# First pair's row maxima taken from on-chip q and k, and the second pair's projections moved into the setup phase

A Trainium2 kernel in raw Bass, reviewed for correctness before it was run.

## The reference

~~~python
import numpy as np
import jax
import jax.numpy as jnp
def _softmax(x, axis=-1):
    return jax.nn.softmax(x, axis=axis)
def _gelu(x):
    return jax.nn.gelu(x, approximate=True)
def _silu(x):
    return jax.nn.silu(x)
def _sigmoid(x):
    return jax.nn.sigmoid(x)
def _layernorm(x, axis=-1, eps=1e-05):
    m = jnp.mean(x, axis=axis, keepdims=True)
    v = jnp.var(x, axis=axis, keepdims=True)
    return (x - m) / jnp.sqrt(v + eps)
def _scatter_add(tgt, idx, src, axis=0):
    return tgt.at[idx].add(src)
def _segment_sum(src, seg, n):
    return jax.ops.segment_sum(src, seg, n)
kernel_name = 'mk_xattn_seq_d1_seqx_r4_48f312'
def setup_inputs(seed: int=0):
    np.random.seed(seed)
    _w = jnp.asarray
    def _rec_inputs():
        import jax
        import jax.numpy as jnp
        _rk = jax.random.key(seed)
        x = -0.0002928 + 1 * jax.random.normal(jax.random.fold_in(_rk, 1), (32, 256, 256), jnp.float32)
        _lenS = 256 - jax.random.randint(jax.random.fold_in(_rk, 7), (32,), 0, max(1, 256 // 4) + 1, jnp.int32)
        _lenS2 = 77 - jax.random.randint(jax.random.fold_in(_rk, 8), (32,), 0, max(1, 77 // 4) + 1, jnp.int32)
        _ctx_1024P = jax.random.normal(jax.random.fold_in(_rk, 11), (32, 16, 256), jnp.float32)
        _ctx_1024c = jax.random.dirichlet(jax.random.fold_in(_rk, 511), 0.3 * jnp.ones((16,), jnp.float32), (32, 77))
        _ctx_1024t = jnp.einsum('bsk,bkd->bsd', _ctx_1024c, _ctx_1024P)
        _ctx_1024t = _ctx_1024t * jax.lax.rsqrt(jnp.mean(jnp.square(_ctx_1024t)) + 1e-12) * 0.953939
        ctx_1024 = -1.39393e-06 + 0.999914 * (_ctx_1024t + 0.3 * jax.random.normal(jax.random.fold_in(_rk, 611), (32, 77, 256), jnp.float32))
        _validS = jnp.arange(256)[None, :] < _lenS[:, None]
        _validS2 = jnp.arange(77)[None, :] < _lenS2[:, None]
        _causal = jnp.tril(jnp.ones((256, 256), dtype=bool))
        mask_BxSxS2_bk0 = jnp.logical_not(jnp.broadcast_to(_validS2[:, None, :], (32, 256, 77)))
        return (x, ctx_1024, mask_BxSxS2_bk0)
    x, ctx_1024, mask_BxSxS2_bk0 = _rec_inputs()
    def _L0_xattn_setup():
        import jax, jax.numpy as jnp
        import numpy as np
        EPS = 1e-05
        def layer_norm(x, w, b):
            mu = jnp.mean(x, axis=-1, keepdims=True)
            var = jnp.var(x, axis=-1, keepdims=True)
            return (x - mu) * jax.lax.rsqrt(var + EPS) * w + b
        key = jax.random.key(seed)
        ks = jax.random.split(key, 12)
        B, N, M, C = (2, 512, 512, 256)
        H = 16
        hid = 4 * C
        s = lambda d: 1.0 / np.sqrt(d)
        return {'x': jax.random.normal(ks[0], (B, N, C), jnp.float32), 'context': jax.random.normal(ks[1], (B, M, C), jnp.float32), 'xa_mask': jax.random.bernoulli(ks[2], 0.1, (B, N, M)), 'qn_w': jnp.ones((C,), jnp.float32), 'qn_b': jnp.zeros((C,), jnp.float32), 'cn_w': jnp.ones((C,), jnp.float32), 'cn_b': jnp.zeros((C,), jnp.float32), 'n2_w': jnp.ones((C,), jnp.float32), 'n2_b': jnp.zeros((C,), jnp.float32), 'q_w': jax.random.normal(ks[3], (C, C), jnp.float32) * s(C), 'kv_w': jax.random.normal(ks[4], (C, 2 * C), jnp.float32) * s(C), 'proj_w': jax.random.normal(ks[5], (C, C), jnp.float32) * s(C), 'proj_b': jnp.zeros((C,), jnp.float32), 'fc1_w': jax.random.normal(ks[6], (C, hid), jnp.float32) * s(C), 'fc1_b': jnp.zeros((hid,), jnp.float32), 'fc2_w': jax.random.normal(ks[7], (hid, C), jnp.float32) * s(hid), 'fc2_b': jnp.zeros((C,), jnp.float32)}
    _L0_xattn_all = _L0_xattn_setup()
    _L0_xattn_in = {k: v for k, v in _L0_xattn_all.items() if k in ('qn_w', 'qn_b', 'cn_w', 'cn_b', 'n2_w', 'n2_b', 'q_w', 'kv_w', 'proj_w', 'proj_b', 'fc1_w', 'fc1_b', 'fc2_w', 'fc2_b')}
    del _L0_xattn_all
    return {'x': x, 'ctx_1024': ctx_1024, 'mask_BxSxS2_bk0': mask_BxSxS2_bk0, 'L0_xattn_qn_w': _L0_xattn_in['qn_w'], 'L0_xattn_qn_b': _L0_xattn_in['qn_b'], 'L0_xattn_cn_w': _L0_xattn_in['cn_w'], 'L0_xattn_cn_b': _L0_xattn_in['cn_b'], 'L0_xattn_n2_w': _L0_xattn_in['n2_w'], 'L0_xattn_n2_b': _L0_xattn_in['n2_b'], 'L0_xattn_q_w': _L0_xattn_in['q_w'], 'L0_xattn_kv_w': _L0_xattn_in['kv_w'], 'L0_xattn_proj_w': _L0_xattn_in['proj_w'], 'L0_xattn_proj_b': _L0_xattn_in['proj_b'], 'L0_xattn_fc1_w': _L0_xattn_in['fc1_w'], 'L0_xattn_fc1_b': _L0_xattn_in['fc1_b'], 'L0_xattn_fc2_w': _L0_xattn_in['fc2_w'], 'L0_xattn_fc2_b': _L0_xattn_in['fc2_b']}
def reference(x, ctx_1024, mask_BxSxS2_bk0, L0_xattn_qn_w, L0_xattn_qn_b, L0_xattn_cn_w, L0_xattn_cn_b, L0_xattn_n2_w, L0_xattn_n2_b, L0_xattn_q_w, L0_xattn_kv_w, L0_xattn_proj_w, L0_xattn_proj_b, L0_xattn_fc1_w, L0_xattn_fc1_b, L0_xattn_fc2_w, L0_xattn_fc2_b):
    import jax
    import jax.numpy as jnp
    def _L0_xattn_ref(x, context, xa_mask, qn_w, qn_b, cn_w, cn_b, n2_w, n2_b, q_w, kv_w, proj_w, proj_b, fc1_w, fc1_b, fc2_w, fc2_b):
        import jax, jax.numpy as jnp
        import numpy as np
        EPS = 1e-05
        def layer_norm(x, w, b):
            mu = jnp.mean(x, axis=-1, keepdims=True)
            var = jnp.var(x, axis=-1, keepdims=True)
            return (x - mu) * jax.lax.rsqrt(var + EPS) * w + b
        B, N, C = x.shape
        M = context.shape[1]
        H = 16
        D = C // H
        scale = D ** (-0.5)
        xq = layer_norm(x, qn_w, qn_b)
        ctx = layer_norm(context, cn_w, cn_b)
        q = (xq @ q_w).reshape(B, N, H, D)
        kv = (ctx @ kv_w).reshape(B, M, 2, H, D)
        k, v = (kv[:, :, 0], kv[:, :, 1])
        attn = jnp.einsum('bnhd,bmhd->bhnm', q, k) * scale
        neg = -jnp.finfo(attn.dtype).max
        attn = jnp.where(xa_mask[:, None, :, :], neg, attn)
        attn = jax.nn.softmax(attn, axis=-1)
        out = jnp.einsum('bhnm,bmhd->bnhd', attn, v).reshape(B, N, C)
        out = out @ proj_w + proj_b
        x = x + out
        h = layer_norm(x, n2_w, n2_b)
        h = jax.nn.gelu(h @ fc1_w + fc1_b, approximate=False) @ fc2_w + fc2_b
        return x + h
    x = _L0_xattn_ref(x, ctx_1024, mask_BxSxS2_bk0, L0_xattn_qn_w, L0_xattn_qn_b, L0_xattn_cn_w, L0_xattn_cn_b, L0_xattn_n2_w, L0_xattn_n2_b, L0_xattn_q_w, L0_xattn_kv_w, L0_xattn_proj_w, L0_xattn_proj_b, L0_xattn_fc1_w, L0_xattn_fc1_b, L0_xattn_fc2_w, L0_xattn_fc2_b)
    return x
_drawn_inputs = setup_inputs
def setup_inputs(seed=0):
    import zlib
    import numpy as np
    out = dict(_drawn_inputs(seed))
    spreads = {'L0_xattn_qn_w': (1.0, 0.2),
     'L0_xattn_qn_b': (0.0, 0.38),
     'L0_xattn_cn_w': (1.0, 0.2),
     'L0_xattn_cn_b': (0.0, 0.1),
     'L0_xattn_n2_w': (1.0, 0.2),
     'L0_xattn_n2_b': (0.0, 0.1),
     'L0_xattn_proj_b': (0.0, 0.1),
     'L0_xattn_fc1_b': (0.0, 0.1),
     'L0_xattn_fc2_b': (0.0, 0.1)}
    factors = {}
    for name, (base, spread) in spreads.items():
        noise = np.random.default_rng([zlib.crc32(name.encode()), seed]).standard_normal(out[name].shape)
        drawn = base * np.exp(spread * noise) if base else spread * noise
        out[name] = jnp.asarray(drawn.astype(out[name].dtype))
    for name, factor in factors.items():
        out[name] = (out[name] * factor).astype(out[name].dtype)
    return out
~~~

## The kernel before

This version passed the check below.

Parts that the change does not touch are left out, as marked.

~~~python
import concourse.bass as bass
from concourse import mybir
from contextlib import ExitStack
def xattn_block(nc, x, ctx, maskT, qn_w, qn_b, cn_w, cn_b, n2_w, n2_b, q_w, kv_w, proj_w, proj_b,
                fc1_w, fc1_b, fc2_w, fc2_b, out):
    F32 = mybir.dt.float32
    F32R = mybir.dt.float32r
    ALU = mybir.AluOpType
    ACT = mybir.ActivationFunctionType
    X = mybir.AxisListType.X
    B, N, C = x.shape
    M = ctx.shape[1]
    HID = fc1_w.shape[1]
    H, D = 16, 16
    P = 128
    EPS = 1e-5
    SCALE = float(D) ** -0.5
    BIG = float(2 ** 100)
    FLOOR = -float(2 ** 98)
    GONE = -float(2 ** 99)
    NB = 2
    PAIRS = B // NB
    TT = NB * N // P
    TB = N // P
    KC = C // P
    HC = HID // P
    G = H * D // P
    TN = TT * P
    MX = M + 1
    QROWS = 3 * D
    SHIFT = M + QROWS
    ALIVE = SHIFT + 1
    SROWS = ALIVE + 1
    RG = 6
    RROWS = QROWS + M
    RBANKS = TT * RG // 2
    QUADS = H // 4
    PB = NB * H // 2
    E = 2 * D
    NSLOT = 3
    es = ExitStack()
    with es:
        def sb(name, shape, dt=F32):
            return es.enter_context(nc.sbuf_tensor(name, shape, dt))
        def sem(name):
            return es.enter_context(nc.semaphore(name))
# ... lines 47 to 52 left out
        bias = sb("bias", [P, 2 * G + HC])
        bv = sb("bv", [MX, C])
        projb = sb("projb", [P, C])
        fc2b = sb("fc2b", [P, C])
        ident = sb("ident", [P, P])
        neg_half = sb("neg_half", [P, TT + NB])
        eps = sb("eps", [P, TT + NB])
        carrier = sb("carrier", [P, 1])
        warm = sb("warm", [P, 1])
        xa = sb("xa", [P, TT, C])
        xin = [sb(f"xin{k}", [P, TT, C]) for k in range(2)]
        cn = sb("cn", [M, NB, C])
        mask_u8 = sb("mask_u8", [M, NB, N], maskT.dtype)
        stats = sb("stats", [P, TT + NB, 6])
        moms = sb("moms", [P, TT + NB, 2])
        rstd = sb("rstd", [P, TT + NB])
        stats2 = sb("stats2", [P, TT, 6])
        moms2 = sb("moms2", [P, TT, 2])
        rstd2 = sb("rstd2", [P, TT])
# ... lines 72 to 76 left out
        with ExitStack() as before_o:
            q_hi, q_lo = (before_o.enter_context(nc.sbuf_tensor(n, [P, G, TN], F32R)) for n in ("q_hi", "q_lo"))
        oT_hi = [sb(f"oT_hi{b}", [P, G, N], F32R) for b in range(NB)]
        oT_lo = [sb(f"oT_lo{b}", [P, G, N], F32R) for b in range(NB)]
        k_hi, k_lo = sb("k_hi", [P, G, NB, MX], F32R), sb("k_lo", [P, G, NB, MX], F32R)
        QM = sb("QM", [SROWS, H, TN], F32R)
        KM = sb("KM", [SROWS, H, NB, MX], F32R)
        KR = sb("KR", [RROWS, H, NB, MX], F32R)
        V = sb("V", [MX, NB, H, E])
        shift = sb("shift", [P, H + 1, TT])
        shiftT = cT_lo[0:(H + 1) * TT].rearrange("p k n -> p (k n)")[:, 0:P]
        QR = sb("QR", [RROWS, RG, TN], F32R)
        probs = sb("probs", [MX, NSLOT, 4, N])
        o_inv = sb("o_inv", [P, 2, G * N // 32, 1])
        g_f = [sb(f"g_f{k}", [P, TN]) for k in range(2)]
        o_mix, oT = g_f
        with ExitStack() as before_g:
            def raw(name, k, n):
                return before_g.enter_context(nc.sbuf_tensor(name, [P, k, n], F32))
            raw_w1, raw_w2 = raw("raw_w1", KC, HID), raw("raw_w2", HC, C)
            raw_q, raw_kv, raw_p = raw("raw_q", KC, C), raw("raw_kv", KC, 2 * C), raw("raw_p", G, C)
            pat_m, pat_r = raw("pat_m", 1, MX), raw("pat_r", 1, MX)
# ... lines 99 to 101 left out
            vec_rows = before_g.enter_context(nc.sbuf_tensor("vec_rows", [6 * KC + HC, P], F32))
        g_hi, g_lo = sb("g_hi", [P, HC, TN], F32R), sb("g_lo", [P, HC, TN], F32R)
        qd = nc.dram_tensor("qd", [2, H * D, TN], F32, kind="Internal").ap()
        kd = nc.dram_tensor("kd", [2, H * D, NB * MX], F32, kind="Internal").ap()
        sd = nc.dram_tensor("sd", [(H + 1) * TT, P], F32, kind="Internal").ap()
        ST = [es.enter_context(nc.psum_tensor(f"ST{k}", [P, 512], F32)) for k in range(2)]
        F = [es.enter_context(nc.psum_tensor(f"F{k}", [P, 512], F32)) for k in range(2)]
        A = [es.enter_context(nc.psum_tensor(f"A{k}", [P, 512], F32)) for k in range(4)]
        cT_cols = A[2][:, 0:KC * NB * MX].rearrange("p (k n) -> p k n", k=KC)
        k_cols = A[2][:, 0:G * NB * MX].rearrange("p (g n) -> p g n", g=G)
        XT = (A[3], A[1])
        Q = (A[3], F[1])
        VP = A[2]
        RB = (ST[0], ST[1], A[0], A[3])
        PROJ = (A[1], A[2])
        HT = (A[3], A[0])
        SHT = A[1]
        FC1 = (F[0], F[1], A[3], A[0])
        LAST = (A[1], A[2], ST[0], ST[1])
        def max_bank(r):
            return RB[r % 4] if r < 8 else ST[r % 2]
        consts = sem("consts")
# ... lines 124 to 127 left out
        rows_loaded = sem("rows_loaded")
        vecs_mm = sem("vecs_mm")
        vecs_done = sem("vecs_done")
        bv_in_done = sem("bv_in_done")
        bias_mm = sem("bias_mm")
        w_hi_done = sem("w_hi_done")
        setup_done = sem("setup_done")
        setup2_done = sem("setup2_done")
        pat_done = sem("pat_done")
        xa_loaded = sem("xa_loaded")
        xin_loaded = sem("xin_loaded")
        ctx_loaded = sem("ctx_loaded")
        mask_loaded = sem("mask_loaded")
        mask_max = sem("mask_max")
        mask_qk = sem("mask_qk")
        stats_done = sem("stats_done")
        moms_done = sem("moms_done")
        rstd_step = sem("rstd_step")
        xn_done = sem("xn_done")
# ... lines 147 to 200 left out
        QM_LOADS, QR_LOADS, K_STORES, Q_STORES = 6 * 16, 6 * 16, 2 * 16, 4 * 16
        MASK_PARTS = 4
        def least(n):
            return max(n, 0) if isinstance(n, int) else n
        def mlp_weight_part(n):
# ... lines 206 to 209 left out
            return w2_hi[:, k], w2_lo[:, k], raw_w2[:, k], None
        def pairs_of(eng, body):
            body(0, 0, False, True, True)
            body(1, 1, True, True, True)
# ... lines 214 to 217 left out
            body(PAIRS - 1, 1, True, False, False)
        def gather_k_for_maxima(eng, j):
            eng.wait_ge(k_stored, K_STORES * (j + 1))
            for_max = KR[M:RROWS].bitcast(F32).rearrange("p h b m -> p h (b m)")
            per_head = kd[0].rearrange("(h d) n -> d h n", d=D)
            for a in range(3):
                eng.dma_start(for_max[a * D:(a + 1) * D, a:H - 1:3], per_head[:, a:H - 1:3]).then_inc(qr_loaded, 16)
            eng.dma_start(for_max[2 * D:, H - 1:H], per_head[:, H - 1:H]).then_inc(qr_loaded, 16)
        def gather_k_for_scores(eng, j):
            eng.wait_ge(s_mm, PB * j)
            for a, part in enumerate((0, 0, 1)):
                eng.dma_start(KM[M + a:SHIFT:3].bitcast(F32).rearrange("p h b m -> p h (b m)"),
                              kd[part].rearrange("(h d) n -> d h n", d=D)).then_inc(qm_loaded, 16)
        def spread_shift(eng, j):
            eng.wait_ge(shiftT_done, j + 1)
            eng.dma_start(sd, shiftT.bitcast(F32)).then_inc(shift_stored, 16)
            eng.wait_ge(shift_stored, 16 * (j + 1))
            eng.dma_start(QM[SHIFT:ALIVE].bitcast(F32).rearrange("o h (t p) -> o (h t) p", p=P),
                          sd[0:H * TT].unsqueeze(0)).then_inc(shift_loaded, 16)
            eng.dma_start(QM[ALIVE:SROWS].bitcast(F32).rearrange("o h (t p) -> o h t p", p=P),
                          sd[H * TT:].unsqueeze(0).unsqueeze(0).to_broadcast([1, H, TT, P])).then_inc(shift_loaded, 16)
        block = es.enter_context(nc.Block())
        @block.sync
        def _(sp):
            def x_rows(j):
                return x.rearrange("b (t p) c -> p (b t) c", p=P)[:, bass.ts(j, TT), :]
            def load_xa(j):
                if not isinstance(j, int):
                    sp.wait_ge(consts, CONSTS)
                sp.wait_ge(xT_mm, KC * j)
                sp.dma_start(xa[:], x_rows(j)).then_inc(xa_loaded, 16)
            def load_xin(j, par):
                if not isinstance(j, int):
                    sp.wait_ge(consts, CONSTS)
                sp.wait_ge(y_stored, least(32 * (j - 1)))
                sp.dma_start(xin[par][:], x_rows(j)).then_inc(xin_loaded, 16)
            def load_ctx(j):
                if not isinstance(j, int):
                    sp.wait_ge(consts, CONSTS)
                sp.wait_ge(cT_mm, j)
                sp.dma_start(cn[:], ctx.rearrange("b m c -> m b c")[:, bass.ts(j, NB), :]).then_inc(ctx_loaded, 16)
            def load_mask(j):
                if not isinstance(j, int):
                    sp.wait_ge(consts, CONSTS)
                sp.wait_ge(mask_qk, MASK_PARTS * j)
                sp.dma_start(mask_u8[:], maskT.rearrange("b m n -> m b n")[:, bass.ts(j, NB), :]).then_inc(mask_loaded, 16)
            def store_k(j):
                sp.wait_ge(k_lo_done, G * (j + 1))
                for part, src in enumerate((k_hi, k_lo)):
                    sp.dma_start(kd[part].rearrange("(g p) n -> p g n", p=P),
                                 src[:].bitcast(F32).rearrange("p g b m -> p g (b m)")).then_inc(k_stored, 16)
            def store_q(j, g):
                for part, src, done in ((0, q_hi, q_hi_done), (1, q_lo, q_lo_done)):
                    sp.wait_ge(done, G * j + g + 1)
                    sp.dma_start(qd[part, g * P:(g + 1) * P], src[:, g].bitcast(F32)).then_inc(q_stored, 16)
            def gather_q_for_maxima(j):
                sp.wait_ge(q_stored, Q_STORES * (j + 1))
                sp.dma_start(QR[M:RROWS, 0:RG - 1].bitcast(F32),
                             qd[0, 0:(RG - 1) * QROWS].rearrange("(g r) n -> r g n", r=QROWS)).then_inc(qr_loaded, 16)
                sp.dma_start(QR[M:RROWS, RG - 1].bitcast(F32), qd[0, H * D - QROWS:]).then_inc(qr_loaded, 16)
            def gather_q_for_scores(j):
                sp.wait_ge(s_mm, PB * j)
                for a, part in enumerate((0, 1, 0)):
                    sp.dma_start(QM[M + a:SHIFT:3].bitcast(F32),
                                 qd[part].rearrange("(h d) n -> d h n", d=D)).then_inc(qm_loaded, 16)
            def store(j, par, half):
                sp.wait_ge(consts, CONSTS)
                sp.wait_ge(y_done, 2 * j + half + 1)
                dst = out.rearrange("b (t p) c -> p (b t) c", p=P)
                sp.dma_start(dst[:, bass.ds(j * TT + half * 2, 2), :], xin[par][:, 2 * half:2 * half + 2]).then_inc(y_stored, 16)
            load_ctx(0)
            load_xa(0)
            for dst, src in ((raw_kv, kv_w), (raw_q, q_w)):
                sp.dma_start(dst[:], src.rearrange("(k p) n -> p k n", p=P)).then_inc(qkv_loaded, 16)
            load_mask(0)
            for dst, src in ((raw_w1, fc1_w), (raw_w2, fc2_w)):
                sp.dma_start(dst[:], src.rearrange("(k p) n -> p k n", p=P)).then_inc(mlp_loaded, 16)
            for qq in range(2):
                for i in range(4):
                    rows = slice(32 * i + 16 * qq, 32 * i + 16 * qq + 16)
                    sp.dma_start(raw_p[rows], proj_w.rearrange("(q g i d) c -> q i d g c", q=2, g=G, i=4)[qq, i]).then_inc(pw_loaded, 16)
            load_ctx(1)
            load_xa(1)
            store_k(0)
            store_q(0, 0)
            store_q(0, 1)
            gather_q_for_maxima(0)
            gather_k_for_scores(sp, 0)
            gather_q_for_scores(0)
            load_mask(1)
            load_xin(0, 0)
            def body(j, par, mlp, prep, ahead):
                if ahead:
                    load_ctx(j + 2)
                    load_xa(j + 2)
                if prep:
                    store_k(j + 1)
                    store_q(j + 1, 0)
                    gather_k_for_maxima(sp, j + 1)
                    store_q(j + 1, 1)
                    gather_q_for_maxima(j + 1)
                    gather_k_for_scores(sp, j + 1)
                    gather_q_for_scores(j + 1)
                if mlp:
                    store(j - 1, 1 - par, 0)
                if ahead:
                    load_mask(j + 2)
                if mlp:
                    store(j - 1, 1 - par, 1)
                if prep:
                    spread_shift(sp, j + 1)
                    load_xin(j + 1, 1 - par)
            pairs_of(sp, body)
            for t in range(TT):
                sp.wait_ge(y_done, 2 * (PAIRS - 1) + t + 1)
                sp.dma_start(out.rearrange("b (t p) c -> p (b t) c", p=P)[:, (PAIRS - 1) * TT + t:(PAIRS - 1) * TT + t + 1, :],
                             xin[1][:, t:t + 1]).then_inc(y_stored, 16)
            sp.wait_ge(y_stored, 32 * (PAIRS - 1) + 16 * TT)
        @block.gpsimd
        def _(pool):
            pool.memset(ident[:], 0.0).then_inc(consts, 1)
            pool.memset(pat_m[:], 0.0).then_inc(consts, 1)
            pool.memset(pat_r[:], 0.0).then_inc(consts, 1)
            pool.memset(count[:], 1.0).then_inc(consts, 1)
            pool.memset(neg_half[:], -0.5).then_inc(consts, 1)
            pool.memset(eps[:], EPS).then_inc(consts, 1)
            pool.memset(moms[:], 1.0).then_inc(consts, 1)
            pool.memset(k_hi[:].bitcast(F32), 0.0).then_inc(consts, 1)
            pool.memset(k_lo[:].bitcast(F32), 0.0).then_inc(consts, 1)
            pool.memset(V[:], 1.0).then_inc(consts, 1)
            pool.wait_ge(consts, 10)
            pool.affine_select(out=ident[:], in_=ident[:], compare_op=ALU.not_equal, fill=1.0, base=0,
                               pattern=[[-1, P]], channel_multiplier=1).then_inc(consts, 1)
            pool.affine_select(out=pat_m[:, 0, 0:M], in_=pat_m[:, 0, 0:M], compare_op=ALU.not_equal, fill=-BIG, base=0,
                               pattern=[[-1, M]], channel_multiplier=1).then_inc(consts, 1)
            pool.affine_select(out=pat_r[:, 0, 0:M], in_=pat_r[:, 0, 0:M], compare_op=ALU.not_equal, fill=-BIG, base=0,
                               pattern=[[-1, M]], channel_multiplier=1).then_inc(consts, 1)
            pool.affine_select(out=V[:].rearrange("p b h e -> p (b h e)"), in_=V[:].rearrange("p b h e -> p (b h e)"),
                               compare_op=ALU.not_equal, fill=float(M), base=-M,
                               pattern=[[0, NB * H * E]], channel_multiplier=1).then_inc(consts, 1)
            pool.memset(count[:, :, M:MX], float(M)).then_inc(consts, 1)
            pool.affine_select(out=pat_m[:, 0, M:MX], in_=pat_m[:, 0, M:MX], compare_op=ALU.not_equal, fill=-BIG, base=-ALIVE,
                               pattern=[[0, 1]], channel_multiplier=1).then_inc(consts, 1)
            pool.wait_ge(consts, 16)
            pool.affine_select(out=pat_m[:, 0, 0:M], in_=pat_m[:, 0, 0:M], compare_op=ALU.not_equal, fill=1.0, base=-SHIFT,
                               pattern=[[0, M]], channel_multiplier=1).then_inc(consts, 1)
            pool.wait_ge(consts, CONSTS)
            def rstd_x(j):
                pool.wait_ge(xn_done, TT * j)
                pool.wait_ge(cn_done, NB * j)
                pool.wait_ge(moms_done, (TT + NB) * (j + 1))
                pool.tensor_tensor(rstd[:], moms[:, :, 1], eps[:], ALU.add).then_inc(rstd_step, 1)
                pool.wait_ge(rstd_step, 2 * j + 1)
                pool.tensor_tensor(rstd[:], rstd[:], neg_half[:], ALU.pow).then_inc(rstd_step, 1)
# ... lines 372 to 413 left out
        def _(act):
# ... lines 415 to 440 left out
            def q_high(j, g):
                act.wait_ge(q_mm, G * j + g + 1)
                act.wait_ge(q_stored, Q_STORES * j)
                act.activation(q_hi[:, g], Q[g][:], ACT.Identity, bias=bias[:, g:g + 1]).then_inc(q_hi_done, 1)
            def shift_rows(j):
                act.wait_ge(shiftT_mm, j + 1)
                act.wait_ge(shift_stored, 16 * j)
                act.activation(shiftT, SHT[0:(H + 1) * TT, 0:P], ACT.Copy).then_inc(shiftT_done, 1)
            def exp(j, p):
                quad = p // 2
# ... lines 451 to 454 left out
            def high_o(j, b, nxt):
                act.wait_ge(q_stored, Q_STORES * nxt)
                act.wait_ge(oT_done, NB * j + b + 1)
                act.wait_ge(proj_mm, least(NB * (j - 1) + b + 1))
                act.activation(oT_hi[b][:].rearrange("p g n -> p (g n)"), oT[:], ACT.Copy).then_inc(o_hi_done, 1)
            def mask_for_maxima(j):
                act.wait_ge(mask_loaded, 16 * (j + 1))
                act.wait_ge(r_mm, RBANKS * j)
                act.activation(QR[0:M], mask_u8[:].rearrange("p b n -> p (b n)").unsqueeze(1).to_broadcast([M, RG, TN]),
                               ACT.Copy).then_inc(mask_max, 1)
            def mask_for_scores(j):
                act.wait_ge(mask_loaded, 16 * (j + 1))
                act.wait_ge(s_mm, PB * j)
# ... lines 468 to 480 left out
                if k < HC - 2:
                    act.activation(g_hi[:, k], FC1[k % 4][:], ACT.Gelu, bias=b1).then_inc(g_hi_done, 1)
            act.activation(KM[:].rearrange("p h b m -> p (h b) m"), pat_m[0:SROWS].to_broadcast([SROWS, H * NB, MX]),
                           ACT.Copy).then_inc(pat_done, 1)
            mask_for_maxima(0)
            act.wait_ge(setup_done, 2 + 1)
            k_high(0)
            q_high(0, 0)
            q_high(0, 1)
            act.wait_ge(pat_done, 2)
            gather_k_for_maxima(act, 0)
            proj_weight_high()
            for n in range(8):
                mlp_weight_high(n)
            mask_for_scores(0)
            shift_rows(0)
            spread_shift(act, 0)
            def body(j, par, mlp, prep, ahead):
                for p in range(PB):
                    exp(j, p)
                    if prep and p == 3:
                        k_high(j + 1)
                    if prep and p == 5:
                        q_high(j + 1, 0)
                    if prep and p == 9:
                        q_high(j + 1, 1)
                high_o(j, 0, j + 2 if prep else j + 1)
                if prep:
                    mask_for_maxima(j + 1)
                high_o(j, 1, j + 2 if prep else j + 1)
                if prep:
                    mask_for_scores(j + 1)
                hT_high(j, 0)
                hT_high(j, 1)
# ... lines 515 to 527 left out
        def _(dve):
            def low(dst, src, hi):
                return dve.tensor_tensor(dst, src, hi.bitcast(F32), ALU.subtract)
            def ln_stats(j):
# ... lines 532 to 545 left out
            def normalise_ctx(j):
                dve.wait_ge(rstd_step, 2 * (j + 1))
                for b in range(NB):
                    dve.tensor_scalar(cn[:, b], cn[:, b], moms[0:M, TT + b, 0:1], rstd[0:M, TT + b:TT + b + 1],
                                      ALU.subtract, ALU.mult).then_inc(cn_done, 1)
            def normalise_x(j):
                dve.wait_ge(rstd_step, 2 * (j + 1))
# ... lines 553 to 614 left out
            def add_x(j, par, half):
                dve.wait_ge(proj_mm, 2 * j + half + 1)
                dve.wait_ge(xb_done, j + 1)
                rows = xin[par][:, 2 * half:2 * half + 2]
                dve.tensor_tensor(rows, PROJ[half][:].rearrange("p (t c) -> p t c", c=C), rows, ALU.add).then_inc(x1_done, 1)
            def h_moments(j, par, half):
                dve.wait_ge(x1_done, 2 * j + half + 1)
# ... lines 622 to 628 left out
            def h_normalise(j, par, half):
                dve.wait_ge(rstd2_step, 4 * j + 2 * half + 2)
                dve.wait_ge(o_mix_done, NB * (j + 1))
                for t in (2 * half, 2 * half + 1):
                    dve.tensor_scalar(hn[:, t], xin[par][:, t], moms2[:, t, 0:1], rstd2[:, t:t + 1],
                                      ALU.subtract, ALU.mult).then_inc(hn_done, 1)
            def hT_low(j, k):
                dve.wait_ge(hT_hi_done, KC * j + k + 1)
# ... lines 637 to 644 left out
            def add_x1(j, par, half):
                dve.wait_ge(f2_mm, 2 * j + half + 1)
                dve.wait_ge(x1b_done, j + 1)
                rows = xin[par][:, 2 * half:2 * half + 2]
                dve.tensor_tensor(rows, F[half][:].rearrange("p (t c) -> p t c", c=C), rows, ALU.add).then_inc(y_done, 1)
            def weight_low(lo, raw, hi, nw, k, n):
                dve.wait_ge(w_hi_done, n)
                dve.scalar_tensor_tensor(out=lo, in0=raw, scalar=vecs[:, nw, k:k + 1], in1=hi.bitcast(F32),
                                         op0=ALU.mult, op1=ALU.subtract).then_inc(setup_done, 1)
            def proj_weight_low():
                dve.wait_ge(w_hi_done, 2 * KC + 1)
                low(pw_lo[:], raw_p[:], pw_hi[:]).then_inc(setup_done, 1)
            def mlp_weight_low(n):
                hi, lo, raw, k = mlp_weight_part(n)
                weight_low(lo, raw, hi, 4, k, 2 * KC + 1 + n + 1)
            def fc1_bias_evacuate():
                dve.wait_ge(bias_mm, 3)
                dve.tensor_tensor(bias[:, 2 * G:], F[0][:, 2 * G:2 * G + HC], fc1b[:, 0], ALU.add).then_inc(setup_done, 1)
            dve.wait_ge(consts, CONSTS)
            ln_stats(0)
            ln_moments(0)
            dve.wait_ge(vecs_mm, 1)
            dve.tensor_copy(vecs[:].rearrange("p v k -> p (v k)"), A[1][:, 0:6 * KC]).then_inc(vecs_done, 1)
            dve.tensor_copy(fc1b[:, 0], A[1][:, 6 * KC:6 * KC + HC]).then_inc(vecs_done, 1)
            normalise_ctx(0)
            normalise_x(0)
            for k in range(KC):
                weight_low(kvw_lo[:, k], raw_kv[:, k], kvw_hi[:, k], 2, k, k + 1)
            dve.wait_ge(bias_mm, 1)
            dve.tensor_copy(bias[:, 0:2 * G], ST[1][:, 0:2 * G]).then_inc(setup_done, 1)
            cT_split(0)
            xT_split(0, 0)
            for k in range(KC):
                weight_low(qw_lo[:, k], raw_q[:, k], qw_hi[:, k], 0, k, KC + k + 1)
            xT_split(0, 1)
            for k in range(KC):
                dve.tensor_scalar(bv_in[:, k], count[:, 0], vecs[:, 3, k:k + 1], None, ALU.mult).then_inc(bv_in_done, 1)
            k_low(0)
            dve.tensor_copy(KR[:].rearrange("p h b m -> p (h b) m"), pat_r[0:RROWS].to_broadcast([RROWS, H * NB, MX])).then_inc(pat_done, 1)
            q_low(0, 0)
            q_low(0, 1)
            dve.wait_ge(bias_mm, 2)
            dve.tensor_copy(bv[:], ST[0][0:MX, 0:C]).then_inc(setup_done, 1)
            dve.wait_ge(setup_done, QKV_READY)
            v_values(0)
            ln_stats(1)
            ln_moments(1)
            proj_weight_low()
            for n in range(4):
                mlp_weight_low(n)
            fc1_bias_evacuate()
            for r in range(RBANKS):
                row_max(0, r)
            shifts(0)
            normalise_ctx(1)
            normalise_x(1)
            def body(j, par, mlp, prep, ahead):
                if prep:
                    cT_split(j + 1)
                    xT_split(j + 1, 0)
                    xT_split(j + 1, 1)
                if mlp:
                    g_low(j - 1, HC - 1)
                if prep:
                    k_low(j + 1)
                    q_low(j + 1, 0)
                if prep:
                    q_low(j + 1, 1)
                o_tokens(j, 0)
                o_columns(j, 0)
                if ahead:
                    ln_stats(j + 2)
                    ln_moments(j + 2)
                o_tokens(j, 1)
                o_columns(j, 1)
                if mlp:
# ... lines 721 to 762 left out
            for t in range(TT):
                dve.wait_ge(f2_mm, 2 * (PAIRS - 1) + t + 1)
                dve.tensor_tensor(xin[1][:, t], LAST[t][:, 0:C], xin[1][:, t], ALU.add).then_inc(y_done, 1)
        @block.tensor
        def _(pe):
            def product(dst, terms):
                n = 0
                for (a_hi, a_lo), (b_hi, b_lo) in terms:
# ... lines 771 to 773 left out
                return last
            def cT(j):
                pe.wait_ge(cn_done, NB * (j + 1))
                for k in range(KC):
                    for b in range(NB):
                        last = pe.transpose(cT_cols[:, k, b * MX:b * MX + M], cn[:, b, k * P:(k + 1) * P], ident[0:M, 0:M])
                last.then_inc(cT_mm, 1)
            def xT(j, k):
                pe.wait_ge(xn_done, TT * (j + 1))
                for t in range(TT):
                    last = pe.transpose(XT[k][:, t * P:(t + 1) * P], xa[:, t, k * P:(k + 1) * P], ident[:])
                last.then_inc(xT_mm, 1)
            def k_proj(j):
                pe.wait_ge(cT_lo_done, j + 1)
                for g in range(G):
                    cols = slice(g * P, (g + 1) * P)
                    last = product(k_cols[:, g],
                                   [((kvw_hi[:, k, cols], kvw_lo[:, k, cols]), (cT_hi[:, k], cT_lo[:, k])) for k in range(KC)])
                last.then_inc(k_mm, 1)
            def v_proj(j):
                for b in range(NB):
                    rows = slice(b * MX, (b + 1) * MX)
                    last = product(VP[0:MX, b * C:(b + 1) * C],
                                   [((cT_hi[:, k, rows], cT_lo[:, k, rows]), (kvw_hi[:, k, C:], kvw_lo[:, k, C:])) for k in range(KC)])
                last.then_inc(v_mm, 1)
            def q_proj(j, g):
                pe.wait_ge(xT_lo_done, KC * (j + 1))
                cols = slice(g * P, (g + 1) * P)
                product(Q[g][:], [((qw_hi[:, k, cols], qw_lo[:, k, cols]), (xT_hi[:, k], xT_lo[:, k]))
                                  for k in range(KC)]).then_inc(q_mm, 1)
            def maxima(j, r):
                t, c = divmod(r, RG // 2)
                b = t // TB
                tok = slice(t * P, (t + 1) * P)
                if r == 0:
                    pe.wait_ge(qr_loaded, QR_LOADS * (j + 1))
                    pe.wait_ge(mask_max, j + 1)
                if r == 0:
                    pe.wait_ge(max_done, RBANKS * j)
                elif r >= 4:
                    pe.wait_ge(max_done, RBANKS * j + (r - 3 if r < 10 else r - 1))
                for half in range(2):
                    h = 6 * c + 3 * half
                    n = min(3, H - h)
                    last = pe.matmul(max_bank(r)[:, 3 * half * MX:(3 * half + n) * MX].rearrange("p (h m) -> p h m", m=MX),
                                     QR[:, 2 * c + half, tok], KR[:, h:h + n, b], start=True, stop=True)
                last.then_inc(r_mm, 1)
            def shift_transpose(j):
                pe.wait_ge(shift_done, 2 * (j + 1))
                pe.transpose(SHT[0:(H + 1) * TT, 0:P], shift[:].rearrange("p h t -> p (h t)"), ident[:]).then_inc(shiftT_mm, 1)
            def scores(j, p):
                b, hp = divmod(p, H // 2)
                if p < 2:
                    pe.wait_ge(mask_qk, MASK_PARTS * (j + 1))
                    pe.wait_ge(qm_loaded, QM_LOADS * (j + 1))
                    pe.wait_ge(shift_loaded, 32 * (j + 1))
                else:
                    pe.wait_ge(exp_done, PB * j + p - 1)
                for i in range(2):
                    h = 2 * hp + i
                    last = pe.matmul(ST[p % 2][0:MX, i * N:(i + 1) * N], KM[:, h, b], QM[:, h, b * N:(b + 1) * N],
                                     start=True, stop=True)
                last.then_inc(s_mm, 1)
            def attend(j, quad):
                b, q = divmod(quad, QUADS)
                qq, g = divmod(q, 2)
                pe.wait_ge(exp_done, PB * j + 2 * quad + 2)
                for i in range(4):
                    last = pe.matmul(A[2 * b + qq][32 * i:32 * (i + 1), g * N:(g + 1) * N], V[:, b, 4 * q + i],
                                     probs[:, quad % NSLOT, i], start=True, stop=True)
                last.then_inc(pv_mm, 1)
            def project(j, b):
                pe.wait_ge(setup_done, QKV_READY + 1)
                pe.wait_ge(o_lo_done, NB * j + b + 1)
                for t in range(TB):
                    tok = slice(t * P, (t + 1) * P)
                    last = product(PROJ[b][:, t * C:(t + 1) * C],
                                   [((oT_hi[b][:, g, tok], oT_lo[b][:, g, tok]), (pw_hi[:, g], pw_lo[:, g])) for g in range(G)])
                last.then_inc(proj_mm, 1)
            def hT(j, k):
                pe.wait_ge(hn_done, TT * (j + 1))
                for t in range(TT):
                    last = pe.transpose(HT[k][:, t * P:(t + 1) * P], hn[:, t, k * P:(k + 1) * P], ident[:])
                last.then_inc(hT_mm, 1)
            def fc1(j, k):
                if k >= 4:
# ... lines 860 to 873 left out
            def fc2(j, t, k):
# ... lines 875 to 883 left out
                if t % 2 and k == HC - 1:
                    last.then_inc(f2_mm, 1)
            def bias_columns(bank, raw, nb, at, cnt):
                for m in range(cnt):
# ... lines 888 to 890 left out
                return last
            def fc1_bias():
                pe.wait_ge(mlp_loaded, 2 * 16)
                bias_columns(F[0], raw_w1, 5, 2 * G, HC).then_inc(bias_mm, 1)
            def keep_warm(bank, n):
                for _ in range(n):
                    pe.matmul(bank[:], kvw_hi[:, 0, 0:P], kvw_hi[:, 0], start=True, stop=True)
            pe.wait_ge(consts, CONSTS)
            for _ in range(4):
                pe.matmul(A[0][:, 0:P], ident[:], ident[:], start=True, stop=True)
            pe.wait_ge(vecs_loaded, 7 * 16)
            nv = 6 * KC + HC
            pe.transpose(A[1][:, 0:nv], vec_rows[:], ident[0:nv, 0:nv]).then_inc(vecs_mm, 1)
            for _ in range(5):
                pe.matmul(A[0][:, 0:P], ident[:], ident[:], start=True, stop=True)
# ... lines 906 to 916 left out
            q_proj(0, 0)
            q_proj(0, 1)
            pe.wait_ge(bv_in_done, KC)
            for k in range(KC):
                last = pe.matmul(ST[0][0:MX, 0:C], bv_in[:, k], raw_kv[:, k, C:],
                                 start=(k == 0), stop=(k == KC - 1))
            last.then_inc(bias_mm, 1)
            pe.wait_ge(k_lo_done, G)
            v_proj(0)
            fc1_bias()
            pe.wait_ge(setup_done, QKV_READY)
            for r in range(RBANKS):
                maxima(0, r)
            shift_transpose(0)
            pe.wait_ge(setup_done, ALL_READY)
            pe.wait_ge(shift_stored, 16)
            keep_warm(F[0], 8)
            def body(j, par, mlp, prep, ahead):
                pe.wait_ge(hT_lo_done, KC * j)
                scores(j, 0)
                scores(j, 1)
                pe.wait_ge(v_done, j + 1)
                if prep:
                    cT(j + 1)
                    pe.wait_ge(gelu_done, least(HC * j - 1))
                    xT(j + 1, 0)
                    pe.wait_ge(shiftT_done, j + 1)
                    xT(j + 1, 1)
                early = 3 if prep else HC - 2
                if mlp:
                    for k in range(early):
                        fc2(j - 1, 0, k)
                scores(j, 2)
                scores(j, 3)
                if prep:
                    k_proj(j + 1)
                scores(j, 4)
                scores(j, 5)
                pe.wait_ge(gelu_done, HC * j)
                attend(j, 0)
                if prep:
                    q_proj(j + 1, 0)
                scores(j, 6)
                scores(j, 7)
                attend(j, 1)
                if prep:
                    q_proj(j + 1, 1)
                scores(j, 8)
                scores(j, 9)
                if prep:
                    pe.wait_ge(xT_lo_done, KC * (j + 2))
                attend(j, 2)
                scores(j, 10)
                scores(j, 11)
                if mlp and prep:
# ... lines 972 to 1042 left out
CONSTS = 17
QKV_READY = 2 + 2 + 2
ALL_READY = QKV_READY + 1 + 4 + 1
_INS = ['x', 'ctx_1024', 'mask_BxSxS2_bk0', 'L0_xattn_qn_w', 'L0_xattn_qn_b', 'L0_xattn_cn_w', 'L0_xattn_cn_b',
        'L0_xattn_n2_w', 'L0_xattn_n2_b', 'L0_xattn_q_w', 'L0_xattn_kv_w', 'L0_xattn_proj_w', 'L0_xattn_proj_b',
        'L0_xattn_fc1_w', 'L0_xattn_fc1_b', 'L0_xattn_fc2_w', 'L0_xattn_fc2_b']
def kernel(**inputs):
# ... lines 1050 to 1055 left out
    for name in _INS:
# ... lines 1057 to 1061 left out
        args.append(nc.dram_tensor(f"in_{name}", a.shape, _mybir.dt.from_np(a.dtype), kind="ExternalInput").ap())
    shape = arrays["in_x"].shape
    args.append(nc.dram_tensor("out_0", shape, _mybir.dt.float32, kind="ExternalOutput").ap())
# ... lines 1065 to 1068 left out
~~~

## The change

The change shortens the start of the kernel. For pair 0 the row maxima no longer wait for q and k to travel through DRAM: each head's k is masked into `k_own`, multiplied directly by `q_hi`, and the key mask is added by a second accumulating matmul. The transposes, splits and k and q projections of pair 1 move from the first body trip into setup, where they fill time spent waiting for the shift rows. The DMA order on the sync queue is rearranged so that score operands load early and the shift store is followed by other work before its gather.

~~~diff
--- before.py
+++ after.py
@@ -58,8 +58,9 @@
         neg_half = sb("neg_half", [P, TT + NB])
         eps = sb("eps", [P, TT + NB])
         carrier = sb("carrier", [P, 1])
         warm = sb("warm", [P, 1])
+        own = sb("own", [P, H // G])
         xa = sb("xa", [P, TT, C])
         xin = [sb(f"xin{k}", [P, TT, C]) for k in range(2)]
         cn = sb("cn", [M, NB, C])
         mask_u8 = sb("mask_u8", [M, NB, N], maskT.dtype)
@@ -85,8 +86,10 @@
         V = sb("V", [MX, NB, H, E])
         shift = sb("shift", [P, H + 1, TT])
         shiftT = cT_lo[0:(H + 1) * TT].rearrange("p k n -> p (k n)")[:, 0:P]
         QR = sb("QR", [RROWS, RG, TN], F32R)
+        with ExitStack() as before_probs:
+            k_own = before_probs.enter_context(nc.sbuf_tensor("k_own", [P, G, H // G, NB * MX], F32R))
         probs = sb("probs", [MX, NSLOT, 4, N])
         o_inv = sb("o_inv", [P, 2, G * N // 32, 1])
         g_f = [sb(f"g_f{k}", [P, TN]) for k in range(2)]
         o_mix, oT = g_f
@@ -133,8 +136,10 @@
         w_hi_done = sem("w_hi_done")
         setup_done = sem("setup_done")
         setup2_done = sem("setup2_done")
         pat_done = sem("pat_done")
+        own_done = sem("own_done")
+        k_own_done = sem("k_own_done")
         xa_loaded = sem("xa_loaded")
         xin_loaded = sem("xin_loaded")
         ctx_loaded = sem("ctx_loaded")
         mask_loaded = sem("mask_loaded")
@@ -227,11 +232,12 @@
             eng.wait_ge(s_mm, PB * j)
             for a, part in enumerate((0, 0, 1)):
                 eng.dma_start(KM[M + a:SHIFT:3].bitcast(F32).rearrange("p h b m -> p h (b m)"),
                               kd[part].rearrange("(h d) n -> d h n", d=D)).then_inc(qm_loaded, 16)
-        def spread_shift(eng, j):
+        def store_shift(eng, j):
             eng.wait_ge(shiftT_done, j + 1)
             eng.dma_start(sd, shiftT.bitcast(F32)).then_inc(shift_stored, 16)
+        def gather_shift(eng, j):
             eng.wait_ge(shift_stored, 16 * (j + 1))
             eng.dma_start(QM[SHIFT:ALIVE].bitcast(F32).rearrange("o h (t p) -> o (h t) p", p=P),
                           sd[0:H * TT].unsqueeze(0)).then_inc(shift_loaded, 16)
             eng.dma_start(QM[ALIVE:SROWS].bitcast(F32).rearrange("o h (t p) -> o h t p", p=P),
@@ -274,11 +280,12 @@
                 sp.wait_ge(q_stored, Q_STORES * (j + 1))
                 sp.dma_start(QR[M:RROWS, 0:RG - 1].bitcast(F32),
                              qd[0, 0:(RG - 1) * QROWS].rearrange("(g r) n -> r g n", r=QROWS)).then_inc(qr_loaded, 16)
                 sp.dma_start(QR[M:RROWS, RG - 1].bitcast(F32), qd[0, H * D - QROWS:]).then_inc(qr_loaded, 16)
-            def gather_q_for_scores(j):
+            def gather_q_for_scores(j, rows=(0, 1, 2)):
                 sp.wait_ge(s_mm, PB * j)
-                for a, part in enumerate((0, 1, 0)):
+                for a in rows:
+                    part = a % 2
                     sp.dma_start(QM[M + a:SHIFT:3].bitcast(F32),
                                  qd[part].rearrange("(h d) n -> d h n", d=D)).then_inc(qm_loaded, 16)
             def store(j, par, half):
                 sp.wait_ge(consts, CONSTS)
@@ -299,13 +306,17 @@
             load_ctx(1)
             load_xa(1)
             store_k(0)
             store_q(0, 0)
+            sp.wait_ge(k_stored, K_STORES)
+            gather_k_for_scores(sp, 0)
             store_q(0, 1)
-            gather_q_for_maxima(0)
-            gather_k_for_scores(sp, 0)
-            gather_q_for_scores(0)
+            sp.wait_ge(q_stored, Q_STORES)
+            gather_q_for_scores(0, (0, 1))
             load_mask(1)
+            store_shift(sp, 0)
+            gather_q_for_scores(0, (2,))
+            gather_shift(sp, 0)
             load_xin(0, 0)
             def body(j, par, mlp, prep, ahead):
                 if ahead:
                     load_ctx(j + 2)
@@ -324,9 +335,10 @@
                     load_mask(j + 2)
                 if mlp:
                     store(j - 1, 1 - par, 1)
                 if prep:
-                    spread_shift(sp, j + 1)
+                    store_shift(sp, j + 1)
+                    gather_shift(sp, j + 1)
                     load_xin(j + 1, 1 - par)
             pairs_of(sp, body)
             for t in range(TT):
                 sp.wait_ge(y_done, 2 * (PAIRS - 1) + t + 1)
@@ -486,24 +498,26 @@
             act.wait_ge(setup_done, 2 + 1)
             k_high(0)
             q_high(0, 0)
             q_high(0, 1)
-            act.wait_ge(pat_done, 2)
-            gather_k_for_maxima(act, 0)
+            mask_for_scores(0)
             proj_weight_high()
-            for n in range(8):
+            for n in range(4):
                 mlp_weight_high(n)
-            mask_for_scores(0)
             shift_rows(0)
-            spread_shift(act, 0)
+            for n in range(4, 8):
+                mlp_weight_high(n)
+            k_high(1)
+            q_high(1, 0)
+            q_high(1, 1)
             def body(j, par, mlp, prep, ahead):
                 for p in range(PB):
                     exp(j, p)
-                    if prep and p == 3:
+                    if prep and mlp and p == 3:
                         k_high(j + 1)
-                    if prep and p == 5:
+                    if prep and mlp and p == 5:
                         q_high(j + 1, 0)
-                    if prep and p == 9:
+                    if prep and mlp and p == 9:
                         q_high(j + 1, 1)
                 high_o(j, 0, j + 2 if prep else j + 1)
                 if prep:
                     mask_for_maxima(j + 1)
@@ -659,9 +673,12 @@
                 weight_low(lo, raw, hi, 4, k, 2 * KC + 1 + n + 1)
             def fc1_bias_evacuate():
                 dve.wait_ge(bias_mm, 3)
                 dve.tensor_tensor(bias[:, 2 * G:], F[0][:, 2 * G:2 * G + HC], fc1b[:, 0], ALU.add).then_inc(setup_done, 1)
+            dve.wait_ge(consts, 13)
+            dve.tensor_copy(KR[:].rearrange("p h b m -> p (h b) m"), pat_r[0:RROWS].to_broadcast([RROWS, H * NB, MX])).then_inc(pat_done, 1)
             dve.wait_ge(consts, CONSTS)
+            dve.tensor_reduce(own[:], ident[:].rearrange("p (h d) -> p h d", d=D), X, ALU.add).then_inc(own_done, 1)
             ln_stats(0)
             ln_moments(0)
             dve.wait_ge(vecs_mm, 1)
             dve.tensor_copy(vecs[:].rearrange("p v k -> p (v k)"), A[1][:, 0:6 * KC]).then_inc(vecs_done, 1)
@@ -679,37 +696,45 @@
             xT_split(0, 1)
             for k in range(KC):
                 dve.tensor_scalar(bv_in[:, k], count[:, 0], vecs[:, 3, k:k + 1], None, ALU.mult).then_inc(bv_in_done, 1)
             k_low(0)
-            dve.tensor_copy(KR[:].rearrange("p h b m -> p (h b) m"), pat_r[0:RROWS].to_broadcast([RROWS, H * NB, MX])).then_inc(pat_done, 1)
+            dve.wait_ge(own_done, 1)
+            for g in range(G):
+                dve.tensor_tensor(k_own[:, g], k_hi[:, g].bitcast(F32).rearrange("p b m -> p (b m)").unsqueeze(1).to_broadcast([P, H // G, NB * MX]),
+                                  own[:].unsqueeze(2).to_broadcast([P, H // G, NB * MX]), ALU.mult).then_inc(k_own_done, 1)
             q_low(0, 0)
             q_low(0, 1)
             dve.wait_ge(bias_mm, 2)
             dve.tensor_copy(bv[:], ST[0][0:MX, 0:C]).then_inc(setup_done, 1)
             dve.wait_ge(setup_done, QKV_READY)
             v_values(0)
             ln_stats(1)
             ln_moments(1)
-            proj_weight_low()
-            for n in range(4):
-                mlp_weight_low(n)
-            fc1_bias_evacuate()
             for r in range(RBANKS):
                 row_max(0, r)
             shifts(0)
             normalise_ctx(1)
             normalise_x(1)
+            cT_split(1)
+            xT_split(1, 0)
+            xT_split(1, 1)
+            k_low(1)
+            q_low(1, 0)
+            q_low(1, 1)
+            proj_weight_low()
+            for n in range(4):
+                mlp_weight_low(n)
+            fc1_bias_evacuate()
             def body(j, par, mlp, prep, ahead):
-                if prep:
+                if prep and mlp:
                     cT_split(j + 1)
                     xT_split(j + 1, 0)
                     xT_split(j + 1, 1)
                 if mlp:
                     g_low(j - 1, HC - 1)
-                if prep:
+                if prep and mlp:
                     k_low(j + 1)
                     q_low(j + 1, 0)
-                if prep:
                     q_low(j + 1, 1)
                 o_tokens(j, 0)
                 o_columns(j, 0)
                 if ahead:
@@ -805,9 +830,9 @@
                 t, c = divmod(r, RG // 2)
                 b = t // TB
                 tok = slice(t * P, (t + 1) * P)
                 if r == 0:
-                    pe.wait_ge(qr_loaded, QR_LOADS * (j + 1))
+                    pe.wait_ge(qr_loaded, QR_LOADS * j)
                     pe.wait_ge(mask_max, j + 1)
                 if r == 0:
                     pe.wait_ge(max_done, RBANKS * j)
                 elif r >= 4:
@@ -816,8 +841,28 @@
                     h = 6 * c + 3 * half
                     n = min(3, H - h)
                     last = pe.matmul(max_bank(r)[:, 3 * half * MX:(3 * half + n) * MX].rearrange("p (h m) -> p h m", m=MX),
                                      QR[:, 2 * c + half, tok], KR[:, h:h + n, b], start=True, stop=True)
+                last.then_inc(r_mm, 1)
+            def first_maxima(r):
+                t, c = divmod(r, RG // 2)
+                b = t // TB
+                tok = slice(t * P, (t + 1) * P)
+                if r == 0:
+                    pe.wait_ge(q_hi_done, G)
+                    pe.wait_ge(k_own_done, G)
+                    pe.wait_ge(pat_done, 2)
+                    pe.wait_ge(mask_max, 1)
+                elif r >= 4:
+                    pe.wait_ge(max_done, r - 3 if r < 10 else r - 1)
+                h = 6 * c
+                while h < min(6 * c + 6, H):
+                    n = min(3 - h % 3, H // G - h % (H // G), H - h)
+                    dst = max_bank(r)[:, (h - 6 * c) * MX:(h - 6 * c + n) * MX].rearrange("p (h m) -> p h m", m=MX)
+                    g, own_h = divmod(h, H // G)
+                    pe.matmul(dst, q_hi[:, g, tok], k_own[:, g, own_h:own_h + n, b * MX:(b + 1) * MX], start=True, stop=False)
+                    last = pe.matmul(dst, QR[0:M, 0, tok], KR[0:M, h:h + n, b], start=False, stop=True)
+                    h += n
                 last.then_inc(r_mm, 1)
             def shift_transpose(j):
                 pe.wait_ge(shift_done, 2 * (j + 1))
                 pe.transpose(SHT[0:(H + 1) * TT, 0:P], shift[:].rearrange("p h t -> p (h t)"), ident[:]).then_inc(shiftT_mm, 1)
@@ -922,22 +967,30 @@
                                  start=(k == 0), stop=(k == KC - 1))
             last.then_inc(bias_mm, 1)
             pe.wait_ge(k_lo_done, G)
             v_proj(0)
-            fc1_bias()
             pe.wait_ge(setup_done, QKV_READY)
             for r in range(RBANKS):
-                maxima(0, r)
+                first_maxima(r)
             shift_transpose(0)
+            keep_warm(F[0], 4)
+            pe.wait_ge(v_done, 1)
+            cT(1)
+            xT(1, 0)
+            pe.wait_ge(shiftT_done, 1)
+            xT(1, 1)
+            fc1_bias()
+            k_proj(1)
+            q_proj(1, 0)
+            q_proj(1, 1)
             pe.wait_ge(setup_done, ALL_READY)
-            pe.wait_ge(shift_stored, 16)
-            keep_warm(F[0], 8)
+            keep_warm(F[0], 4)
             def body(j, par, mlp, prep, ahead):
                 pe.wait_ge(hT_lo_done, KC * j)
                 scores(j, 0)
                 scores(j, 1)
                 pe.wait_ge(v_done, j + 1)
-                if prep:
+                if prep and mlp:
                     cT(j + 1)
                     pe.wait_ge(gelu_done, least(HC * j - 1))
                     xT(j + 1, 0)
                     pe.wait_ge(shiftT_done, j + 1)
@@ -947,20 +1000,20 @@
                     for k in range(early):
                         fc2(j - 1, 0, k)
                 scores(j, 2)
                 scores(j, 3)
-                if prep:
+                if prep and mlp:
                     k_proj(j + 1)
                 scores(j, 4)
                 scores(j, 5)
                 pe.wait_ge(gelu_done, HC * j)
                 attend(j, 0)
-                if prep:
+                if prep and mlp:
                     q_proj(j + 1, 0)
                 scores(j, 6)
                 scores(j, 7)
                 attend(j, 1)
-                if prep:
+                if prep and mlp:
                     q_proj(j + 1, 1)
                 scores(j, 8)
                 scores(j, 9)
                 if prep:
~~~

## The check

The check is the build for the chip, then a run in the instruction-level simulator with its race detector on. The run must end, and the outputs must be finite and agree with the reference within bounds. The ways it can end:

A. it passes
B. a data race: two accesses to the same memory (SBUF, PSUM or DRAM) that nothing orders, a PSUM bank conflict among them
C. a semaphore race: a wait that different increments can meet, or an increment or clear that is not ordered with a wait and can change what the wait sees
D. deadlock or hang: instructions wait on each other for ever, whether the build finds the cycle, the simulator stops, or the run times out
E. NaN or inf turns up in an output or on the way
F. wrong values: finite, but they differ from the reference by more than the check allows
G. a read of memory that was never written or still holds another tile's data, or an access out of bounds
H. the build refuses the kernel: no space, an operand or instruction that the hardware rules do not allow, or a check of the builder such as low-precision accumulation
I. the chip stops the program with an error

## The review, before the run

**`first_maxima` arithmetic.** `own[p,h]` is 1 exactly when p//16 == h, so `k_own` keeps only its own head's 16 rows and K=128 gives the per-head dot product. The head runs are 3+3, 2+1+3 and 3+1. None crosses g, and each bank holds at most 468 columns. Each start/stop group closes before the next `start=True` clears the bank's bits, so finished data survives. Column M stays zero. Safe.

**Banks.** The `max_done` waits match the old ones. ST0, ST1 and A3 are freed by `setup_done` 6 and `q_hi_done` 2. `xT(1,0)` reuses A3 after `shift_done`, hence after every `row_max`. `cT(1)` reuses A2 after `v_done`. `xT(1,1)` reuses A1 after `shiftT_done`. F0 is read only after `bias_mm` 3. Safe.

**Counts.**
- `consts` 13 is `pat_r`, the thirteenth in-order Pool increment.
- `setup_done` still runs 6, 7, 11, 12.
- `qr_loaded` now starts at pair 1, and `QR_LOADS * j` matches that.
- `qm_loaded` is still six DMAs, and `a % 2` gives parts 0, 1, 0.
- `r_mm` is 12 for pair 0.

**`k_own` under `probs`.** It takes 9984 of 12288 bytes. `exp(0,0)` follows `s_mm`, then `shift_loaded`, then the maxima. Safe.

**`q_hi` and `k_hi` reuse.** `q_high(1,g)` waits for `q_stored` 64 and for `q_mm` behind the maxima on PE. The `k_own` reads precede `cT_split(1)` on DVE, which precedes `k_proj(1)` and `k_high(1)`. Safe.

**Deadlock.** DVE reaches `shifts(0)` before anything that needs pair 1, apart from `ln_stats(1)` and `ln_moments(1)`, which need only its ctx and x loads. ACT runs `shift_rows(0)` before `k_high(1)`. SP's `load_mask(1)` needs only ACT's earlier `mask_for_scores(0)`. No cycle found.

**Least trusted: `shiftT` lies inside `cT_lo`.** `shiftT = cT_lo[0:(H+1)*TT]...` is written by ACT in `shift_rows(0)` and read by the SP DMA into `sd`. `cT_split(1)` on DVE overwrites the same bytes.

Formerly `cT(1)` followed `scores(0,0)` on PE. That waits for `shift_loaded` 32, so the store had finished. Setup also had `pe.wait_ge(shift_stored, 16)`, now deleted.

Now PE goes from `shift_transpose(0)` through four warm-up matmuls and `v_done` to `cT(1)`. The `shiftT_done` wait comes only afterwards, before `xT(1,1)`, and it covers A1 rather than the store. `cT_mm` 2 therefore says nothing about `shift_rows(0)` or the `sd` DMA. Unless the omitted `cT_split` itself waits for `shift_stored`, DVE's write races both. The margin is small: six normalise operations and the transposes against an activation, possibly queued behind `mlp_weight_high`, plus a DMA of about 2 µs. The visible `act.wait_ge(shift_stored, 16 * j)` protects only the next `shift_rows`.

**Second doubt: `qd` and `kd` reuse.** `store_k(1)` and `store_q(1,g)` wait only for compute. That compute used to follow `qm_loaded` through `scores(0,0)`; it no longer does. `gather_q_for_scores(0, (2,))` still reads `qd[0]`, with no completion wait before `store_q(1,0)`. The Trainium skill's DMA page says that DMAs on one queue are not mutually ordered. The old setup read `kd` on SP without waiting for `k_stored`, relying on the later `q_stored`, and passed. The detector may therefore count queue order.

**Others.** `own` adds 32 bytes per partition to what looks like a full SBUF. The `tensor_reduce` argument order cannot be checked against a visible use. Pair 1 onwards keeps the old numerics.

Chances: A 0.39, B 0.48, C 0.02, D 0.03, E 0.01, F 0.02, G 0.01, H 0.04, I 0.00.

Forecast: B

## The result

The version failed with a data race.

~~~text
RaceCondition: Single-core race (core 0)
WRITE(qd) without proper synchronization with prior op READ(qd) that updates qm_loaded to 96, but this WRITE only waited on qm_loaded >= 48. Both are SDMA packets (numbered per (queue, engine) ring, over the whole run, in the order their producers registered them): prior is packets on HWDGE queue of SP (qSPDynamicHW) engines 0,1,2,3,4,5,6,7,8,9,10,11,12,13,14,15 (#30 on engine 0); current is packets on HWDGE queue of SP (qSPDynamicHW) engines 0,1,2,3,4,5,6,7,8,9,10,11,12,13,14,15 (#38 on engine 0): the two DMAs spray these bytes over their engines differently (or the simulator does not know wh [cut]
Prior Instruction I-99 :  SP DMACopy wait:S[s_mm]>=0 out=[dt.float32@QM_set+647168:[[24576, 16], [512, 16], [1, 512]]] in=[dt.float32@qd_set:[[512, 16], [8192, 16], [1, 512]]] queue=qSPDynamicHW mode=Copy oob_is_err=True cce_op=AluOpType.bypass single_packet=False ant_dge_precooked=False  update:S[qm_loaded]+=16
Current Instruction I-113 :  SP DMACopy wait:S[q_hi_done]>=3 out=[dt.float32@qd_set:[[512, 128], [1, 512]]] in=[dt.float32@q_hi_set:[[1024, 128], [1, 512]]] queue=qSPDynamicHW mode=Copy oob_is_err=True cce_op=AluOpType.bypass single_packet=False ant_dge_precooked=True  update:S[q_stored]+=16
~~~

## The repair

A later version passed the same check. Against the failing version:

~~~diff
--- before.py
+++ after.py
@@ -315,18 +315,20 @@
             load_mask(1)
             store_shift(sp, 0)
             gather_q_for_scores(0, (2,))
             gather_shift(sp, 0)
             load_xin(0, 0)
             def body(j, par, mlp, prep, ahead):
                 if ahead:
                     load_ctx(j + 2)
                     load_xa(j + 2)
+                if prep and not mlp:
+                    sp.wait_ge(qm_loaded, QM_LOADS)
                 if prep:
                     store_k(j + 1)
                     store_q(j + 1, 0)
                     gather_k_for_maxima(sp, j + 1)
                     store_q(j + 1, 1)
                     gather_q_for_maxima(j + 1)
                     gather_k_for_scores(sp, j + 1)
                     gather_q_for_scores(j + 1)
                 if mlp:
~~~

## Why

**The lines.** `qd` is one DRAM buffer reused by every pair. Pair 0's score gathers read it, and pair 1's `store_q` overwrites it. On the sync engine `store_q` waits only for compute: `sp.wait_ge(done, G * j + g + 1)`. No wait on `qm_loaded` stood there before or after the change.

**What ordered it before.** The chain ran through other engines. On PE, `scores(0, 0)` waited for `pe.wait_ge(qm_loaded, QM_LOADS * (j + 1))`, which is 96, and `q_proj(1, 0)` came later in the same body. Its `q_mm` released `q_high(1, 0)` on ACT. That raised `q_hi_done` to 3, which is what `store_q(1, 0)` waits for. Pair 1's store therefore came after all six of pair 0's gathers.

**What the change did.** It put `q_proj(1, 0)`, `q_proj(1, 1)`, `q_high(1, 0)` and `q_high(1, 1)` into setup, ahead of `scores(0, 0)`. The chain to `q_hi_done` no longer passes a `qm_loaded` wait.

**The message.**
- The prior instruction writes at offset 647168 in `QM`. One row holds 16 × 512 = 8192 elements, and 647168 / 8192 = 79 = M + 2. This is `gather_q_for_scores(0, (2,))`, the sixth DMA on `qm_loaded`, hence 96. It reads `qd[0]`.
- The current instruction carries `S[q_hi_done]>=3`, which is G·1 + 0 + 1. It is `store_q(1, 0)`, part 0, writing 128 rows of `qd[0]`.
- Only 48 of the 96 is established, which equals the three `kd` gathers. A likely reason is that they were issued before `store_q(0, 1)`, and `sp.wait_ge(q_stored, Q_STORES)` then covers earlier traffic on the same 16 engines. The later `shift_stored` wait does not add the first two q gathers, perhaps because a 68-row store spreads over only four engines. The message does not state how 48 was derived.

Splitting off row 2 is not the sole cause. By the same count of 48, the gather with a = 0, which also reads `qd[0]`, was unconfirmed too. The tool names only the sixth DMA.

**The repair.** It has one functional line, `sp.wait_ge(qm_loaded, QM_LOADS)` under `if prep and not mlp`. Of the printed calls, `body(0, 0, False, True, True)` alone meets that condition. The line makes SP wait for 96, all six gathers, before `store_k(1)` and `store_q(1, ...)`. The next increments on `qm_loaded` come from gathers issued later on the same engine, so 96 has only one meaning there. From trip 1 on, `q_proj(j + 1)` still sits in the body behind `scores(j, 0)`, so the old chain holds and no wait is needed.

This cures the fault, because the store waits for the reads to complete. Nothing else was touched. The missing `pe.wait_ge(shift_stored, 16)` was not restored, and the later version passed without it. The visible lines do not show what orders `cT_split(1)` after the `sd` store.

## On a chip

The hazard exists on a chip too: the Trainium skill's DMA page says nothing orders DMAs across the 16 engines and that the completion semaphore is the ordering available, and by the tool's message, which is cut off and leaves open that the simulator does not know, the gather and the store here spread the bytes differently. If the store overtook the gather, some of pair 0's `QM` rows would hold pair 1's q and the scores would be silently wrong. Loads, ACT work and `store_k(1)` lie between the two, so it might rarely or never show; not run on a chip.

## The review in hindsight

The letter was right, but the cause was ranked second. "Second doubt: `qd` and `kd` reuse" states it exactly: the compute "used to follow `qm_loaded` through `scores(0,0)`; it no longer does", and the row-2 gather has "no completion wait before `store_q(1,0)`".

The step that weakened it is "The detector may therefore count queue order." That was drawn from the old `kd` read passing behind a `q_stored` wait. There a completion wait followed the `kd` store. Here no such wait is visible between the row-2 gather and the store into `qd`, so the precedent does not carry over. The message's remark that the two DMAs spray these bytes differently suggests that ring order can count where the spread is the same, but it did not help here. The same distinction probably separates the two halves of the doubt: the three `kd` gathers precede `sp.wait_ge(q_stored, Q_STORES)`, and the tool counted 48 as established.

The place "Least trusted", `shiftT` inside `cT_lo`, was not what the tool reported, and the repaired version passed without touching it. The review could not close it because the body of `cT_split` is left out, so the suspicion was fair, but it should have ranked below a gap that the printed lines showed more directly.

## What to carry to other kernels

When work is hoisted out of a loop body, list the waits that stood before it on its engine and check which buffers they protected indirectly, DRAM scratch included. A store that waits only for its producer relies on some other chain to show that the previous readers are done; follow that chain again after the move. The Trainium skill's DMA page names the completion semaphore as the ordering that a kernel author has between DMAs and says that sharing a queue is no substitute, so for a reused DRAM buffer check that a wait on the full count of its gathers, direct or through another engine, comes before the next store.
